# A change to a kernel

A Trainium2 kernel in raw Bass. Each change is traced through the code before it is run; then its result is given, and at the end why.

## The inputs

The reference program's inputs, by name, type and shape:

~~~text
x: float32 [2, 256, 512]
ctx_4096: float32 [2, 512, 512]
L0_attn_Wq: float32 [512, 512]
L0_attn_Wk: float32 [512, 128]
L0_attn_Wv: float32 [512, 128]
L0_attn_Wo: float32 [512, 512]
L0_xattn_Wq: float32 [512, 512]
L0_xattn_bq: float32 [512]
L0_xattn_Wk: float32 [512, 512]
L0_xattn_bk: float32 [512]
L0_ffn_w_gate: float32 [1376, 512]
L0_ffn_w_up: float32 [1376, 512]
L0_ffn_w_down: float32 [512, 1376]
~~~

## The kernel

This version passes the check below. Parts that the changes do not touch are left out, as marked.

~~~python
from contextlib import ExitStack
import numpy as np
import concourse.bass as bass
from concourse import mybir
F32 = mybir.dt.float32
F32R = mybir.dt.float32r
F16 = mybir.dt.float16
BF16 = mybir.dt.bfloat16
ALU = mybir.AluOpType
ACT = mybir.ActivationFunctionType
AX = mybir.AxisListType
P = 128
B, T, D = 2, 256, 512
TT = B * T // P
KD = D // P
HEADS, KV, DH = 32, 8, 16
GROUP = HEADS // KV
NG = B * KV
CTX = 512
PT = CTX // P
INNER = 1376
IT = 11
LAST = INNER - (IT - 1) * P
QK = (HEADS + KV) * DH
QKV = QK + KV * DH
# ... lines 26 to 29 left out
INTER_SCALE = 1.0 / 16
def inner_rows(it):
    return P if it < IT - 1 else LAST
def decoder_layer(nc, x_d, ctx_d, ctxT_d, wqkv_d, wo_d, xwq_d, xwk_d, bq_d, bk_d,
                  gate_d, up_d, down_d, ident_d, mask_d, rope_d, out_d):
    stack = ExitStack()
    with stack:
        def sb(name, shape, dt=F32, where=stack):
            return where.enter_context(nc.sbuf_tensor(name, shape, dt))
        def sem(name):
            return stack.enter_context(nc.semaphore(name))
# ... lines 41 to 44 left out
        wo = sb("wo", [P, KD, D])
# ... lines 46 to 50 left out
        up_q = sb("up_q", [P, KD, INNER], BF16)
# ... lines 52 to 62 left out
        dotp = sb("dotp", [P, 1])
        cvec = sb("cvec", [P, KD + 1])
        vaug = sb("vaug", [P, TT, KV, 2 * DH])
# ... lines 66 to 70 left out
        ones = sb("ones", [P, P])
# ... lines 72 to 76 left out
        part = sb("part", [P, 3, 5])
        tot = sb("tot", [P, 3])
        scl = sb("scl", [P, 3])
        inv = sb("inv", [P, 3])
        out_scale = sb("out_scale", [P, 2])
# ... lines 82 to 89 left out
        down_q = wqkv[:, :, :].rearrange("p a b -> p (a b)").bitcast(BF16)[:, 0:IT * D]
        early = ExitStack()
        stk = sb("stk", [P, 2, HEADS + KV, 4, DH], F32, early)
        qsT = [sb(f"qsT{b}", [P, HEADS // 2, T], F32R, early) for b in range(B)]
        ksT = sb("ksT", [P, KV // 2, B * T], F32R, early)
# ... lines 95 to 99 left out
        ctx_n[0] = sb("ctx_n0", [P, PT, D], F32, late)
        sb("unused", [P, 2 * (HEADS + KV) * 4 * DH - 2 * KD * CTX], F32, late)
# ... lines 102 to 105 left out
        ctx_n[1] = sb("ctx_n1", [P, PT, D], F32, late)
# ... lines 107 to 114 left out
        ps = stack.enter_context(nc.psum_tensor("ps", [P, 8, D], F32))
        x_in = [sem(f"x_in{t}") for t in range(TT)]
        ident_in = sem("ident_in")
        wqkv_in = [sem(f"wqkv_in{k}") for k in range(KD)]
        const_in, xw_in, wo_in, raw_in = (
            sem("const_in"), sem("xw_in"), sem("wo_in"), sem("raw_in"))
        ctxT_in, ctx_in = [sem(f"ctxT_in{b}") for b in range(B)], [sem(f"ctx_in{b}") for b in range(B)]
        m_placed = [sem("m_placed0"), sem("m_placed1")]
        out_stored = sem("out_stored")
        consts_set, bkbc_set, stack_set = sem("consts_set"), sem("bkbc_set"), sem("stack_set")
        dot_ready = sem("dot_ready")
        var_ready, rstd_ready, xn_ready = sem("var_ready"), sem("rstd_ready"), sem("xn_ready")
        xnT_ps, xnT_sb = sem("xnT_ps"), sem("xnT_sb")
        qkv_ps, rope_read, roped_ready, v_sb = (
# ... lines 129 to 136 stand in the diff
        pv_ps, pv_sb, oT_ps, norm_done = sem("pv_ps"), sem("pv_sb"), sem("oT_ps"), sem("norm_done")
        abs_done, inv_ready, pool_whole, dve_whole, tern_ready = (
            sem("abs_done"), sem("inv_ready"), sem("pool_whole"), sem("dve_whole"), sem("tern_ready"))
        tot_ready, dve_step = sem("tot_ready"), sem("dve_step")
        xnb_ready, hT_hi = sem("xnb_ready"), sem("hT_hi")
        gate_ps, up_ps, gate_sb, inter_ready, in_hi_ready, in_lo_ready = (
            sem("gate_ps"), sem("up_ps"), sem("gate_sb"), sem("inter_ready"),
            sem("in_hi_ready"), sem("in_lo_ready"))
        down_ps, out_ready = sem("down_ps"), sem("out_ready")
        def bank(n, width=D):
            return ps[:, n, 0:width]
        def qkv_bank(t):
            return ps[:, 1 + 2 * (t % 2):3 + 2 * (t % 2), :].rearrange("p a b -> p (a b)")
# ... lines 150 to 152 left out
        def st_evacuated(eng, s):
            if s >= 2 * NST:
                wait_side_read(eng, "st", s)
# ... lines 156 to 160 left out
        def st_target(s):
            t, n = divmod(s, NST)
            if n < KV // 2:
                return qsT[t // 2][:, 4 * n:4 * n + 4, (t % 2) * P:(t % 2 + 1) * P]
            return ksT[:, 0:4, t * P:(t + 1) * P]
        def group(i):
            b, g = divmod(i, KV)
            return b, g, g // 2, 64 * (g % 2)
        def chunks(w):
            if w < 2:
                return [(P, k * INNER, INNER) for k in range(KD)]
            quarter = (IT - 1) * D // 4
            return [(P, k * quarter, quarter) for k in range(4)] + [(LAST, (IT - 1) * D, D)]
        def tern_target(w):
            return [gate_q[:, :, :].rearrange("p a b -> p (a b)"),
                    up_q[:, :, :].rearrange("p a b -> p (a b)"), down_q][w]
# ... lines 177 to 179 left out
        def wait_whole(eng, w, c):
            if (w, c) in POOL_CHUNKS:
                eng.wait_ge(pool_whole, POOL_CHUNKS.index((w, c)) + 1)
            else:
                eng.wait_ge(dve_whole, DVE_CHUNKS.index((w, c)) + 1)
        def norm_no(layer, t):
# ... lines 186 to 234 stand in the diff
        def wait_side_read(eng, *piece):
            s, n = side_at[piece]
            eng.wait_ge(side_read[s], n + 1)
        def side_done(*piece):
            return side_read[side_at[piece][0]]
        def whole(eng, unit, w, c):
# ... lines 241 to 245 left out
            unit.tensor_scalar(v, v, inv[0:rows, w:w + 1], ROUND, ALU.mult, ALU.add
# ... lines 247 to 249 left out
        def _(sp):
# ... lines 251 to 260 left out
            raw_k = raw[:, 0:KD * INNER].rearrange("p (k n) -> p k n", k=KD)
# ... lines 262 to 264 left out
            sp.dma_start(wo[:, :, :], wo_d.rearrange("(k p) n -> p k n", p=P)).then_inc(wo_in, 16)
# ... lines 266 to 278 left out
            for i in range(NG):
                place_maxima(i)
                if i == CTX_LOAD:
                    for n in range(2 * NST, TT * NST):
                        wait_side(sp, "st", n)
# ... lines 284 to 288 left out
                if i in DOWN_LOADS:
                    for k in DOWN_LOADS[i]:
                        sp.wait_ge(tern_ready, CH[1] + k + 1)
                        lo = k * INNER // D
                        hi = min((k + 1) * INNER // D, IT - 1)
# ... lines 294 to 299 left out
            sp.wait_ge(sT_ps, NG)
# ... lines 301 to 305 left out
            sp.wait_ge(out_stored, 16 * TT)
        @block.gpsimd
        def _(pool):
            nc.gpsimd.memset(neghalf[:, :], -0.5).then_inc(consts_set, 1)
            nc.gpsimd.memset(ones[:, :], 1.0).then_inc(consts_set, 1)
            nc.gpsimd.memset(neground[:, :], -ROUND).then_inc(consts_set, 1)
            nc.gpsimd.memset(vaug[:, :, :, DH:2 * DH], 1.0).then_inc(consts_set, 1)
# ... lines 313 to 321 left out
            for s in range(2):
                nc.gpsimd.memset(stk[:, s, HEADS:HEADS + KV, 0, 0:1], -1.0).then_inc(stack_set, 1)
# ... lines 324 to 339 left out
            for it in range(NG + 4):
# ... lines 341 to 350 left out
                side(beside(it, 0) + beside(it, 1))
            side(AFTER)
        @block.scalar
        def _(act):
# ... lines 355 to 358 left out
            def tile_T(t):
                act.wait_ge(xnT_ps, t + 1)
                nc.scalar.copy(xnT[:, :, t * P:(t + 1) * P],
                               bank(0).rearrange("p (k q) -> p k q", k=KD)).then_inc(xnT_sb, 1)
            def heads_high(t, e):
                act.wait_ge(roped_ready, 2 * t + e + 1)
                if t >= 2:
                    act.wait_ge(stT_ps, NST * (t - 1))
                else:
                    act.wait_ge(stack_set, 4)
                r = roped[:, t % 2, :].rearrange("p (h d) -> p h d", d=DH)
                s = stk[:, t % 2, :, :, :].bitcast(F32R)
                if e == 0:
                    nc.scalar.copy(s[:, 0:HEADS, 1:3, :],
                                   r[:, 0:HEADS, :].unsqueeze(2).broadcast_to([P, HEADS, 2, DH])
                                   ).then_inc(hi_ready, 1)
                else:
                    nc.scalar.copy(s[:, HEADS:, 1:4:2, :],
                                   r[:, HEADS:, :].unsqueeze(2).broadcast_to([P, KV, 2, DH])
                                   ).then_inc(hi_ready, 1)
            def stacks(t):
                for s in range(NST * t, NST * t + NST):
                    if s % 2 == 0:
                        act.wait_ge(stT_ps, s + 1)
                        nc.scalar.copy(st_target(s), bank(st_bank(s)).rearrange("p (a q) -> p a q", a=4)
                                       ).then_inc(stT_act, 1)
            def sum_abs(w, c):
# ... lines 386 to 393 stand in the diff
                rows, at, n = chunks(w)[c]
                wait_whole(act, w, c)
                act.wait_ge(abs_done, CH[w + 1])
                nc.scalar.activation(tern_target(w)[0:rows, at:at + n], raw[0:rows, at:at + n], ACT.Sign,
                                     bias=neground[0:rows, :]).then_inc(tern_ready, 1)
            def xattn_prob(t):
                act.wait_ge(xnb_ready, t + 1)
                if t >= 2:
                    wait_side(act, "xpT", t - 2)
                nc.scalar.activation(xprob[:, t % 2, :], side_bank("xs", t), ACT.Exp, bias=xnb[:, t:t + 1],
                                     scale=D ** -0.5, accum_out=xsum[:, t:t + 1]).then_inc(side_done("xs", t), 1)
            def ffn_gate(n):
# ... lines 406 to 410 left out
                nc.scalar.mul(gate_s[0:r, n % 2, :], ps[0:r, 0 + n % 2, 0:T], INTER_SCALE).then_inc(gate_sb, 1)
            def ffn_high(n):
# ... lines 413 to 416 left out
                nc.scalar.copy(in_hi[0:r, n % 3, :], inter[0:r, n % 2, :]).then_inc(in_hi_ready, 1)
            def side(pieces):
                for piece in pieces:
                    kind, arg = piece[0], piece[1:]
                    if kind in ("a", "cc", "g", "xpT"):
                        wait_side(act, *piece)
                    if kind == "a":
                        m, half = arg
# ... lines 425 to 434 stand in the diff
                    elif kind == "abs":
                        sum_abs(*arg)
                    elif kind == "tern":
                        ternary(*arg)
                    elif kind == "cc":
                        nc.scalar.copy(ctx_cols[:, :, arg[0] * P:(arg[0] + 1) * P],
                                       side_bank(*piece).rearrange("p (k q) -> p k q", k=KD)
                                       ).then_inc(side_done(*piece), 1)
                    elif kind == "xT":
                        layer, t = arg
                        wait_side(act, *piece)
                        src = side_bank(*piece).rearrange("p (k q) -> p k q", k=KD)
                        if layer == 1:
                            nc.scalar.copy(xnT[:, :, t * P:(t + 1) * P], src).then_inc(side_done(*piece), 1)
                        else:
                            nc.scalar.copy(h_hi[:, :, t * P:(t + 1) * P], src).then_inc(hT_hi, 1)
                    elif kind == "g":
                        b, half = arg
                        for j in range(2):
                            m = 2 * half + j
                            ins = nc.scalar.activation(gT[:, m, b * T:(b + 1) * T],
                                                       side_bank(*piece)[:, j * T:(j + 1) * T],
                                                       ACT.Identity, bias=cvec[:, m:m + 1])
                        ins.then_inc(side_done(*piece), 1)
                    elif kind == "xs":
                        xattn_prob(arg[0])
                    elif kind == "xpT":
                        t = arg[0]
                        if t >= 2:
                            wait_side(act, "xo", t - 2)
                        nc.scalar.copy(xprobT[:, t % 2, :, :], side_bank(*piece).rearrange("p (k q) -> p k q", k=PT)
                                       ).then_inc(side_done(*piece), 1)
                    elif kind == "ffn":
# ... lines 468 to 484 left out
            nc.scalar.copy(ubc[:, :], bank(0)).then_inc(u_sb, 1)
            sum_abs(0, 2)
            sum_abs(0, 3)
            for it in range(NG + 4):
                i = it - 2
                if 0 <= i < NG:
# ... lines 491 to 493 left out
                    nc.scalar.activation(prob[:, i % 2, :], ps[:, 3:6, :].rearrange("p a b -> p (a b)"),
                                         ACT.Exp, scale=DH ** -0.5).then_inc(exp_done, 1)
                side(beside(it, 0))
                i = it - 3
                if 0 <= i < NG:
# ... lines 499 to 501 left out
                    nc.scalar.copy(oT[:, i % 2, :], bank(7, T)).then_inc(pv_sb, 1)
                side(beside(it, 1))
            side(AFTER)
        @block.vector
        def _(dve):
            steps = [0]
            def link(ins):
                steps[0] += 1
                ins.then_inc(dve_step, 1)
                dve.wait_ge(dve_step, steps[0])
            def tile_of(n):
                return n if n < TT else 2 * ((n - TT) // 4) + n % 2
            def stats(n):
                s = n % 2
                link(nc.vector.bn_stats(stat[:, s, :], x[:, tile_of(n), :]))
                link(nc.vector.bn_aggr(mv[:, s, :], stat[:, s, :]))
# ... lines 518 to 520 left out
            def normalise(n, transposed):
# ... lines 522 to 524 left out
                nc.vector.tensor_scalar(xn[:, s, :], x[:, tile_of(n), :], mv[:, s, 0:1], rstd[:, s:s + 1],
                                        ALU.subtract, ALU.mult).then_inc(xn_ready, 1)
            def rotate(t, e):
                lo, hi = (0, HEADS) if e == 0 else (HEADS, HEADS + KV)
# ... lines 529 to 539 stand in the diff
                halves = src[:, 0:nh * DH].rearrange("p (h e d) -> p h e d", e=2, d=DH // 2)
# ... lines 541 to 558 stand in the diff
                r = roped[:, t % 2, :].rearrange("p (h d) -> p h d", d=DH)
                s = stk[:, t % 2, :, :, :]
                w = s.bitcast(F32R)
                if e == 0:
# ... lines 563 to 573 left out
            link(nc.vector.memset(part[:, :, :], 0.0))
            for t in range(TT):
# ... lines 576 to 579 left out
            for t in range(2):
                rotate(t, 0)
                rotate(t, 1)
                heads_low(t, 0)
                heads_low(t, 1)
                if t == 1:
                    stacks(0)
            nc.vector.tensor_tensor_reduce(stat[:, 0, 0:KD], bqk[:, 0, :], bqk[:, 1, :], 1.0, 0.0,
# ... lines 588 to 597 stand in the diff
                dve.wait_ge(abs_done, CH[w + 1])
                nc.vector.tensor_reduce(tot[:, w:w + 1], part[:, w, :], AX.X, ALU.add).then_inc(tot_ready, 1)
            def add_self(t):
                wait_side(dve, "wo", t)
                nc.vector.tensor_tensor(x[:, t, :], x[:, t, :], side_bank("wo", t), ALU.add
                                        ).then_inc(side_done("wo", t), 1)
                wait_side_read(dve, "wo", t)
                stats(norm_no(1, t))
            def before(layer, t):
                n = norm_no(layer, t) - 2
                if n >= TT:
                    wait_side(dve, "xT", 1 + (n - TT) % 4 // 2, tile_of(n))
                else:
                    dve.wait_ge(xnT_ps, n + 1)
# ... lines 612 to 618 stand in the diff
                link(nc.vector.tensor_tensor(xr[:, t:t + 1], xr[:, t:t + 1], cvec[:, KD:KD + 1], ALU.add))
            def x_bias(t):
                c = slice(t, t + 1)
                wait_side(dve, "xs", t)
                link(nc.vector.tensor_reduce(xmx[:, c], side_bank("xs", t), AX.X, ALU.max))
                link(nc.vector.tensor_tensor(xmx[:, c], xmx[:, c], xr[:, c], ALU.add))
                link(nc.vector.tensor_tensor(xnb[:, c], xr[:, c], xmx[:, c], ALU.subtract))
                nc.vector.tensor_scalar(xnb[:, c], xnb[:, c], D ** -0.5, None, ALU.mult).then_inc(xnb_ready, 1)
            def add_cross(t):
                wait_side_read(dve, "xs", t)
                link(nc.vector.reciprocal(xrs[:, t:t + 1], xsum[:, t:t + 1]))
                wait_side(dve, "xo", t)
                nc.vector.scalar_tensor_tensor(out=x[:, t, :], in0=side_bank("xo", t), scalar=xrs[:, t:t + 1],
                                               in1=x[:, t, :], op0=ALU.mult, op1=ALU.add
                                               ).then_inc(side_done("xo", t), 1)
                wait_side_read(dve, "xo", t)
                stats(norm_no(2, t))
            def h_low(t):
                dve.wait_ge(hT_hi, t + 1)
                nc.vector.tensor_tensor(h_lo[:, :, t * P:(t + 1) * P],
                                        side_bank("xT", 2, t).rearrange("p (k q) -> p k q", k=KD),
                                        h_hi[:, :, t * P:(t + 1) * P], ALU.subtract
                                        ).then_inc(side_done("xT", 2, t), 1)
            def ffn(n):
                if n < B * IT:
# ... lines 644 to 649 left out
                    nc.vector.tensor_tensor(inter[0:r, n % 2, :], gate_s[0:r, n % 2, :], ps[0:r, 2 + n % 2, 0:T],
                                            ALU.mult).then_inc(inter_ready, 1)
# ... lines 652 to 654 left out
                if n and n % IT == 0:
                    b = n // IT - 1
                    dve.wait_ge(down_ps, n)
                    for q in range(2):
                        t = 2 * b + q
# ... lines 660 to 675 stand in the diff
                    elif kind == "c":
                        wait_side(dve, *piece)
                        row = rope_tmp[:, 0:D].rearrange("p (k q) -> p k q", k=KD)
                        nc.vector.tensor_tensor(row, side_bank(*piece).rearrange("p (k q) -> p k q", k=KD),
                                                ident[:, :].unsqueeze(1).broadcast_to([P, KD, P]),
# ... lines 681 to 698 stand in the diff
                        add_self(*arg)
                    elif kind == "n2":
                        cross_input(*arg)
                    elif kind == "xs":
                        x_bias(*arg)
                    elif kind == "xo":
                        add_cross(*arg)
                    elif kind == "n3":
                        normalise(norm_no(2, arg[0]), lambda: before(2, arg[0]))
                    elif kind == "xT" and arg[0] == 2:
                        h_low(arg[1])
                    elif kind == "ffn":
                        ffn(*arg)
            dve.wait_ge(consts_set, 4)
            for it in range(NG + 4):
                i = it - 1
                if 0 <= i < NG:
                    dve.wait_ge(mT_ps, i + 1)
# ... lines 717 to 722 stand in the diff
                    dve.wait_ge(oT_ps, i + 1)
                    o = ps[:, 7, T:2 * T].rearrange("p (q h e) -> p q h e", q=2, h=GROUP)
                    link(nc.vector.reciprocal(rden[:, i % 2, :, :], o[:, :, :, DH]))
                    for q in range(2):
                        nc.vector.tensor_tensor(
                            ctx_tok[b][:, q, 4 * DH * g:4 * DH * (g + 1)].rearrange("p (h d) -> p h d", d=DH),
                            o[:, q, :, 0:DH],
                            rden[:, i % 2, q, :].unsqueeze(2).broadcast_to([P, GROUP, DH]),
                            ALU.mult).then_inc(norm_done, 1)
                side(beside(it, 0))
                i = it
                if i < NG:
# ... lines 735 to 737 left out
                    nc.vector.tensor_reduce(mx[:, i % 2, 0, :], bank(0).rearrange("p (h k) -> p h k", h=GROUP),
                                            AX.X, ALU.max).then_inc(max_done, 1)
                    nc.vector.tensor_reduce(mx[:, i % 2, 1, :],
                                            ps[:, 1:3, :].rearrange("p a (h k) -> p (a h) k", h=2),
                                            AX.X, ALU.max).then_inc(max_done, 1)
                side(beside(it, 1))
            side(AFTER)
        @block.tensor
        def _(pe):
            def transpose_tile(to, src):
                for k in range(KD):
                    mm = nc.tensor.transpose(to[:, k * P:(k + 1) * P], src[:, k * P:(k + 1) * P], ident[:, :])
                return mm
# ... lines 751 to 755 left out
            def project(out, t, e):
                lo, hi = ((0, D), (D, QKV))[e]
                for k in range(KD):
                    if t == 0:
                        pe.wait_ge(wqkv_in[k], 16)
                    mm = nc.tensor.matmul(out, xnT[:, k, t * P:(t + 1) * P], wqkv[:, k, lo:hi],
                                          start=(k == 0), stop=(k == KD - 1))
                return mm
            def stack_T(to, s):
                t = s // NST
                for a in range(4):
                    h = 8 * (s - NST * t) + 2 * a
                    mm = nc.tensor.transpose(to[:, a * P:(a + 1) * P],
                                             stk[:, t % 2, h:h + 2, :, :].rearrange("p h c d -> p (h c d)"),
                                             ident[:, :])
                return mm
# ... lines 772 to 775 left out
                        st_evacuated(pe, s - 3)
                    stack_T(bank(st_bank(s)), s).then_inc(stT_ps, 1)
            def side_products(pieces):
                for piece in pieces:
# ... lines 780 to 786 stand in the diff
                        pe.wait_ge(xnT_sb, arg[0] + 1)
                        mm = project(to, arg[0], 0)
                    elif kind == "pk":
                        mm = project(to[:, 0:QKV - D], arg[0], 1)
                    elif kind == "st":
                        n = arg[0]
                        pe.wait_ge(lo_ready, 2 * (n // NST) + 1 + (n % NST) // (NST - 1))
                        mm = stack_T(to, n)
                    elif kind == "a":
                        m, half = arg
                        if m == 0:
                            pe.wait_ge(xw_in, 32)
                        for k in range(KD):
                            mm = nc.tensor.matmul(to[:, 0:T], xwq[:, k, m * P:(m + 1) * P],
                                                  xwk[:, k, half * T:(half + 1) * T],
                                                  start=(k == 0), stop=(k == KD - 1))
                    elif kind == "c":
# ... lines 804 to 816 stand in the diff
                        mm = transpose_tile(to, ctx_tok[t // 2][:, t % 2, :])
                    elif kind == "wo":
                        t = arg[0]
                        wait_side_read(pe, "cc", t)
                        pe.wait_ge(wo_in, 16)
                        for k in range(KD):
                            mm = nc.tensor.matmul(to, ctx_cols[:, k, t * P:(t + 1) * P], wo[:, k, :],
                                                  start=(k == 0), stop=(k == KD - 1))
                    elif kind == "xT":
                        n = norm_no(*arg)
                        pe.wait_ge(xn_ready, n + 1)
                        mm = transpose_tile(to, xn[:, n % 2, :])
                    elif kind == "g":
                        b, half = arg
# ... lines 831 to 837 stand in the diff
                                mm = nc.tensor.matmul(to[:, j * T:(j + 1) * T], amat[:, k, m * P:(m + 1) * P],
                                                      xnT[:, k, b * T:(b + 1) * T],
                                                      start=(k == 0), stop=(k == KD - 1))
                    elif kind == "xs":
# ... lines 842 to 846 left out
                        for m in range(KD):
                            mm = nc.tensor.matmul(to, gT[:, m, t * P:(t + 1) * P], ctxT[b][:, m, :],
                                                  start=(m == 0), stop=(m == KD - 1))
                    elif kind == "xpT":
                        t = arg[0]
                        wait_side_read(pe, "xs", t)
                        mm = transpose_tile(to, xprob[:, t % 2, :])
                    elif kind == "xo":
                        t = arg[0]
                        wait_side_read(pe, "xpT", t)
                        pe.wait_ge(ctx_in[t // 2], 16)
                        for k in range(PT):
                            mm = nc.tensor.matmul(to, xprobT[:, t % 2, k, :], ctx_n[t // 2][:, k, :],
                                                  start=(k == 0), stop=(k == PT - 1))
                    elif kind == "ffn":
# ... lines 862 to 866 left out
                    if piece in side_at:
                        mm.then_inc(side_full[s], 1)
            def ffn_up(n):
                b, it = divmod(n, IT)
                r = inner_rows(it)
                cols = slice(it * P, it * P + r)
                if it == 0:
# ... lines 874 to 879 stand in the diff
                    pe.wait_ge(gate_sb, n - 1)
                for w, where, ready in ((gate_q, 0, gate_ps), (up_q, 2, up_ps)):
                    if n >= 2 and where == 2:
                        pe.wait_ge(inter_ready, n - 1)
                    for k in range(KD):
                        for h in (h_hi, h_lo):
                            mm = nc.tensor.matmul(ps[0:r, where + n % 2, 0:T], w[:, k, cols],
                                                  h[:, k, b * T:(b + 1) * T],
                                                  start=(k == 0 and h is h_hi), stop=(k == KD - 1 and h is h_lo))
                    mm.then_inc(ready, 1)
            def ffn_down(n):
# ... lines 891 to 897 left out
                for q in range(2):
                    for half in (in_hi, in_lo):
                        mm = nc.tensor.matmul(bank(4 + q), half[0:r, n % 3, q * P:(q + 1) * P],
                                              down_q[0:r, it * D:(it + 1) * D],
                                              start=(it == 0 and half is in_hi),
                                              stop=(it == IT - 1 and half is in_lo))
                mm.then_inc(down_ps, 1)
            pe.wait_ge(ident_in, 16)
            tile_T(0)
            for t in range(2):
                pe.wait_ge(xnT_sb, t + 1)
                project(qkv_bank(t)[:, 0:D], t, 0).then_inc(qkv_ps, 1)
                project(qkv_bank(t)[:, D:QKV], t, 1).then_inc(qkv_ps, 1)
# ... lines 911 to 916 left out
            pe.wait_ge(xnT_sb, TT)
            for k in range(KD):
                mm = nc.tensor.matmul(bank(0), bkbc[:, k, :], xwq[:, k, :], start=(k == 0), stop=(k == KD - 1))
            mm.then_inc(u_ps, 1)
            stacks(0)
            stacks(1)
            def scores_by_query(i):
                b, g, gp, base = group(i)
                rows = slice(base, base + 64)
                if i == 0:
                    pe.wait_ge(u_sb, 1)
# ... lines 928 to 934 stand in the diff
                    pe.wait_ge(max_done, 2 * i)
                keys = ksT[rows, gp, b * T:(b + 1) * T]
                tri = maskb[:, :].unsqueeze(1)
                nc.tensor.matmul(bank(0).rearrange("p (h k) -> p h k", h=4), identb[:, :],
                                 tri.broadcast_to([P, 4, P]), start=True, stop=False, skip_group_check=True)
# ... lines 940 to 945 stand in the diff
                    at = 0
                    nc.tensor.matmul(ps[:, 0, h * P:(h + 1) * P], qsT[b][rows, 4 * gp + h, at:at + P],
                                     keys[:, 0:P], start=False, stop=True, skip_group_check=True)
                for h in range(GROUP):
                    at = P
                    mm = nc.tensor.matmul(ps[:, 1 + h // 2, (h % 2) * T:(h % 2 + 1) * T],
                                          qsT[b][rows, 4 * gp + h, at:at + P], keys,
                                          start=False, stop=True, skip_group_check=True)
                mm.then_inc(smax_ps, 1)
            def maxima_T(i):
# ... lines 956 to 961 stand in the diff
                pe.wait_ge(m_placed[i % 2], 32 * (i // 2 + 1))
                if i >= 1:
                    pe.wait_ge(exp_done, i)
# ... lines 965 to 971 left out
            def weighted_values(i):
# ... lines 973 to 977 left out
                for h in range(GROUP):
                    nc.tensor.matmul(ps[32 * h:32 * h + 32, 7, 0:T], vaug[:, 2 * b, g, :],
                                     prob[:, i % 2, h * T:(h + 1) * T], start=True, stop=False,
                                     tile_position=(0, 32 * h))
                for h in range(GROUP):
                    mm = nc.tensor.matmul(ps[32 * h:32 * h + 32, 7, P:T], vaug[:, 2 * b + 1, g, :],
                                          prob[:, i % 2, 4 * T + h * P:4 * T + (h + 1) * P], start=False,
                                          stop=True, tile_position=(0, 32 * h))
                mm.then_inc(pv_ps, 1)
            def output_T(i):
                pe.wait_ge(pv_sb, i + 1)
                for q in range(2):
                    mm = nc.tensor.transpose(ps[:, 7, T + q * P:T + (q + 1) * P], oT[:, i % 2, q * P:(q + 1) * P],
                                             ident[:, :])
                mm.then_inc(oT_ps, 1)
            pe.wait_ge(consts_set, 4)
            for s in range(2 * NST - 3, 2 * NST):
                st_evacuated(pe, s)
            for it in range(NG + 4):
                if 0 <= it - 4 < NG:
# ... lines 998 to 1003 stand in the diff
                if it < NG:
                    scores_by_query(it)
                if 0 <= it - 3 < NG:
                    weighted_values(it - 3)
                side_products(beside(it, 1))
            pe.wait_ge(norm_done, 2 * NG)
            side_products(AFTER)
def kernel(**inputs):
# ... lines 1012 to 1014 left out
    order = [(2 * n + par) * GROUP + h for n in range(KV // 2) for h in range(GROUP) for par in range(2)]
    wq = a["L0_attn_Wq"].reshape(D, HEADS, DH)[:, order].reshape(D, D)
    freq = (1.0 / np.float32(500000.0) ** (np.arange(0, DH, 2, dtype=np.float32) / np.float32(DH))).astype(np.float32)
# ... lines 1018 to 1020 left out
    rope = np.ascontiguousarray(table.reshape(2, P, 2, DH).transpose(1, 0, 2, 3).astype(np.float32))
    mask = np.where(np.arange(P)[None, :] > np.arange(P)[:, None], np.float32(MASKED), np.float32(0)).astype(np.float32)
    arrays = {
# ... lines 1024 to 1026 left out
        "wo": a["L0_attn_Wo"], "xwq": a["L0_xattn_Wq"], "xwk": a["L0_xattn_Wk"],
# ... lines 1028 to 1034 left out
    out = nc.dram_tensor("out_dram", (B, T, D), F32, kind="ExternalOutput").ap()
# ... lines 1036 to 1038 left out
~~~

## The check

Each version is built for the chip and then run in the instruction-level simulator with its race detector on. The run must end, and the outputs must be finite and agree with the reference within bounds. A version can fail by a data race, a semaphore race, a deadlock, NaN or inf, wrong values, a read of memory that it has not written, or a refusal by the build. The simulator fills memory that was never written with NaN and refuses most reads of bytes that still belong to an earlier tile.

## Change 1, to the kernel above

~~~diff
--- before.py
+++ after.py
@@ -129,8 +129,10 @@
             sem("qkv_ps"), sem("rope_read"), sem("roped_ready"), sem("v_sb"))
         hi_ready, lo_ready = sem("hi_ready"), sem("lo_ready")
         stT_ps, stT_act, stT_dve = sem("stT_ps"), sem("stT_act"), sem("stT_dve")
-        side_full = [sem("side_full0"), sem("side_full1")]
-        side_read = [sem("side_read0"), sem("side_read1")]
+        side_full = [sem(f"side_full{s}") for s in range(4)]
+        side_read = [sem(f"side_read{s}") for s in range(4)]
+        column_ps, column_read = sem("column_ps"), sem("column_read")
+        v_act = sem("v_act")
         u_ps, u_sb = sem("u_ps"), sem("u_sb")
         smax_ps, max_done, mT_ps, m_sb = sem("smax_ps"), sem("max_done"), sem("mT_ps"), sem("m_sb")
         sT_ps, exp_done, causal_done = sem("sT_ps"), sem("exp_done"), sem("causal_done")
@@ -186,49 +188,59 @@
             return t if layer == 0 else TT + 4 * (t // 2) + 2 * (layer - 1) + t % 2
         BESIDE = {
             0: ([("pq", 2)], [("a", 0, 0), ("part", 0)]),
-            1: ([("pk", 2), ("lo", 2, 0)], [("sum", 0), ("pq", 3), ("lo", 2, 1), ("whole", 0, 0)]),
-            2: ([("st", 10)], [("pk", 3), ("lo", 3, 0), ("whole", 0, 1)]),
-            3: ([("lo", 3, 1), ("st", 11), ("tern", 0, 0)], [("a", 0, 1), ("whole", 0, 2), ("whole", 0, 3)]),
-            4: ([("st", 12), ("tern", 0, 1)], [("st", 13), ("tern", 0, 2)]),
-            5: ([("st", 14), ("tern", 0, 3)], [("a", 1, 0)]),
-            6: ([("st", 15)], [("a", 1, 1), ("st", 16)]),
-            7: ([("st", 17), ("abs", 1, 0)], [("a", 2, 0), ("st", 18), ("abs", 1, 1)]),
-            8: ([("st", 19)], [("a", 2, 1), ("abs", 1, 2), ("abs", 1, 3), ("part", 1)]),
-            9: ([], [("c",), ("sum", 1), ("whole", 1, 0), ("whole", 1, 1)]),
-            10: ([("dot",), ("tern", 1, 0)], [("a", 3, 0), ("whole", 1, 2), ("whole", 1, 3)]),
-            11: ([("tern", 1, 1)], [("a", 3, 1), ("cc", 0), ("tern", 1, 2)]),
-            12: ([("cc", 1), ("tern", 1, 3)], [("wo", 0)]),
+            1: ([("rot", 2, 0), ("pk", 2), ("hi", 2, 0)], [("pq", 3), ("lo", 2, 0), ("rot", 2, 1), ("hi", 2, 1)]),
+            2: ([("st", 10), ("rot", 3, 0), ("hi", 3, 0)], [("pk", 3), ("lo", 2, 1), ("lo", 3, 0), ("whole", 0, 0)]),
+            3: ([("rot", 3, 1), ("hi", 3, 1), ("st", 11)], [("a", 0, 1), ("lo", 3, 1), ("whole", 0, 1), ("tern", 0, 0), ("whole", 0, 2)]),
+            4: ([("st", 12), ("tern", 0, 1)], [("a", 1, 0), ("st", 13), ("tern", 0, 2), ("whole", 0, 3)]),
+            5: ([("st", 14), ("tern", 0, 3)], [("a", 1, 1), ("st", 15)]),
+            6: ([("st", 16)], [("a", 2, 0), ("st", 17)]),
+            7: ([("st", 18), ("abs", 1, 0)], [("a", 2, 1), ("abs", 1, 1)]),
+            8: ([("st", 19)], [("a", 3, 0), ("abs", 1, 2)]),
+            9: ([("abs", 1, 3)], [("a", 3, 1), ("part", 1)]),
+            10: ([], [("c",), ("whole", 1, 0), ("whole", 1, 1)]),
+            11: ([("tern", 1, 0)], [("cc", 0), ("whole", 1, 2), ("whole", 1, 3), ("tern", 1, 1)]),
+            12: ([("cc", 1), ("tern", 1, 2)], [("wo", 0), ("tern", 1, 3)]),
             13: ([("wo", 1)], [("n2", 0)]),
-            14: ([("xT", 1, 0), ("n2", 1), ("abs", 2, 0)], [("xT", 1, 1), ("abs", 2, 1)]),
-            15: ([("g", 0, 0), ("abs", 2, 2)], [("g", 0, 1), ("abs", 2, 3), ("abs", 2, 4), ("part", 2)]),
-            16: ([("xs", 0)], [("xs", 1), ("sum", 2), ("whole", 2, 0)]),
+            14: ([("xT", 1, 0), ("n2", 1)], [("xT", 1, 1), ("abs", 2, 0)]),
+            15: ([("g", 0, 0), ("abs", 2, 1)], [("g", 0, 1), ("abs", 2, 2), ("abs", 2, 3), ("abs", 2, 4)]),
+            16: ([("xs", 0), ("part", 2)], [("xs", 1), ("whole", 2, 0)]),
             17: ([("xpT", 0)], [("xpT", 1), ("xo", 0), ("whole", 2, 1), ("tern", 2, 0), ("whole", 2, 2)]),
             18: ([("xo", 1), ("n3", 0), ("tern", 2, 1)], [("xT", 2, 0), ("n3", 1), ("whole", 2, 3), ("tern", 2, 2)]),
             19: ([("whole", 2, 4), ("xT", 2, 1)], [("cc", 2), ("tern", 2, 3), ("tern", 2, 4)]),
         }
+        COLUMN_AT = {2: ("sum", 0), 10: ("sum", 1), 11: ("dot",), 16: ("sum", 2)}
+        ST_ON_ACT = (13, 15, 17)
         UP_LOADS, CTX_LOAD, DOWN_LOADS = {3: (0, 1), 4: (2, 3)}, 8, {10: (0, 1), 11: (2, 3)}
         AFTER = [("cc", 3), ("wo", 2),
                  ("ffn", 0), ("wo", 3), ("n2", 2), ("ffn", 1), ("xT", 1, 2), ("n2", 3), ("ffn", 2), ("xT", 1, 3),
                  ("g", 1, 0), ("g", 1, 1), ("ffn", 3), ("xs", 2), ("xs", 3), ("ffn", 4), ("xpT", 2), ("ffn", 5),
                  ("xo", 2), ("xpT", 3), ("ffn", 6), ("n3", 2), ("xo", 3), ("ffn", 7), ("n3", 3), ("xT", 2, 2), ("ffn", 8),
                  ("xT", 2, 3)] + [("ffn", n) for n in range(9, 2 * IT + 1)]
+        COLUMNS = sorted(COLUMN_AT)
+        def column():
+            return ps[:, 2, T:T + 1]
+        def column_no(piece):
+            return [COLUMN_AT[n] for n in COLUMNS].index(piece) + 1
         def beside(it, half):
             return BESIDE[it][half] if it in BESIDE else []
-        in_bank = ("pq", "pk", "st", "a", "c", "dot", "sum", "cc", "wo", "xT", "g", "xs", "xpT", "xo")
-        side_at, used = {}, [0, 0]
-        for it in range(NG + 4):
-            for piece in beside(it, 0) + beside(it, 1):
-                if piece[0] in in_bank:
-                    side_at[piece] = (0, used[0])
-                    used[0] += 1
-        turn = 1
-        for piece in AFTER:
-            if piece[0] in in_bank:
-                side_at[piece] = (turn, used[turn])
-                used[turn] += 1
-                turn = 1 - turn
+        in_bank = ("pq", "pk", "st", "a", "c", "cc", "wo", "xT", "g", "xs", "xpT", "xo")
+        SIDE_BANKS = (6, 7, 0, 1)
+        side_at, used = {}, [0] * len(SIDE_BANKS)
+        def take_banks(pieces, turns):
+            for n, piece in enumerate([p for p in pieces if p[0] in in_bank]):
+                s = turns[n % len(turns)]
+                side_at[piece] = (s, used[s])
+                used[s] += 1
+        take_banks([p for it in range(NG + 1) for half in range(2) for p in beside(it, half)
+                    if (it, half) != (NG, 1)], (0,))
+        take_banks(beside(NG, 1) + [p for it in range(NG + 1, NG + 4) for half in range(2)
+                                    for p in beside(it, half)], (2, 3, 0))
+        take_banks(AFTER, (1, 0))
+        proj_place = up_q[:, :, :].rearrange("p a b -> p (a b)").bitcast(F32)
+        def proj(t):
+            return proj_place[:, (t % 2) * QK:(t % 2 + 1) * QK]
         def side_bank(*piece):
-            return ps[:, 6 + side_at[piece][0], :]
+            return ps[:, SIDE_BANKS[side_at[piece][0]], :]
         def wait_side(eng, *piece):
             s, n = side_at[piece]
             eng.wait_ge(side_full[s], n + 1)
@@ -386,8 +398,8 @@
                 rows, at, n = chunks(w)[c]
                 if c == 0:
                     act.wait_ge(raw_in, 16 * [1, 1 + KD, 2 + 2 * KD][w])
-                    if w == 2:
-                        act.wait_ge(v_sb, TT)
+                    if w == 1:
+                        act.wait_ge(rope_read, 2 * TT)
                 nc.scalar.activation(tern_target(w)[0:rows, at:at + n], raw[0:rows, at:at + n], ACT.Abs,
                                      accum_out=part[0:rows, w, c:c + 1]).then_inc(abs_done, 1)
             def ternary(w, c):
@@ -425,10 +437,17 @@
                         nc.scalar.copy(amat[:, m, half * T:(half + 1) * T], side_bank(*piece)[:, 0:T]
                                        ).then_inc(side_done(*piece), 1)
                     elif kind == "pq":
-                        heads_high(arg[0], 0)
+                        wait_side(act, *piece)
+                        nc.scalar.copy(proj(arg[0])[:, 0:D], side_bank(*piece)).then_inc(side_done(*piece), 1)
                     elif kind == "pk":
-                        heads_high(arg[0], 1)
-                    elif kind == "st" and arg[0] % 2 == 0:
+                        wait_side(act, *piece)
+                        nc.scalar.copy(vaug[:, arg[0], :, 0:DH], side_bank(*piece)[:, KV * DH:2 * KV * DH].rearrange(
+                            "p (h d) -> p h d", h=KV)).then_inc(v_act, 1)
+                        nc.scalar.copy(proj(arg[0])[:, D:QK], side_bank(*piece)[:, 0:KV * DH]
+                                       ).then_inc(side_done(*piece), 1)
+                    elif kind == "hi":
+                        heads_high(*arg)
+                    elif kind == "st" and arg[0] in ST_ON_ACT:
                         wait_side(act, *piece)
                         nc.scalar.copy(st_target(arg[0]), side_bank(*piece).rearrange("p (a q) -> p a q", a=4)
                                        ).then_inc(side_done(*piece), 1)
@@ -529,11 +548,11 @@
                 nh = hi - lo
                 if t < 2:
                     dve.wait_ge(qkv_ps, 2 * t + e + 1)
-                    src, done = qkv_bank(t)[:, lo * DH:], rope_read
+                    src = qkv_bank(t)[:, lo * DH:]
                 else:
                     name = ("pq" if e == 0 else "pk", t)
-                    wait_side(dve, *name)
-                    src, done = side_bank(*name), side_done(*name)
+                    wait_side_read(dve, *name)
+                    src = proj(t)[:, lo * DH:hi * DH]
                     dve.wait_ge(hi_ready, 2 * (t - 2) + e + 1)
                 to = roped[:, t % 2, lo * DH:hi * DH]
                 tmp = rope_tmp[:, lo * DH:hi * DH]
@@ -541,18 +560,15 @@
                 cos = rope[:, t % 2, 0, :].unsqueeze(1).broadcast_to([P, nh, DH])
                 nc.vector.tensor_tensor(to.rearrange("p (h d) -> p h d", d=DH),
                                         src[:, 0:nh * DH].rearrange("p (h d) -> p h d", d=DH), cos, ALU.mult)
-                if e == 1:
+                if e == 1 and t < 2:
                     nc.vector.tensor_copy(vaug[:, t, :, 0:DH], src[:, nh * DH:nh * DH + KV * DH].rearrange(
                         "p (h d) -> p h d", h=KV)).then_inc(v_sb, 1)
                 for half in range(2):
                     sin = rope[:, t % 2, 1, half * 8:half * 8 + 8].unsqueeze(1).broadcast_to([P, nh, DH // 2])
                     ins = nc.vector.tensor_tensor(tmp.rearrange("p (h e d) -> p h e d", e=2, d=DH // 2)[:, :, half, :],
                                                   halves[:, :, 1 - half, :], sin, ALU.mult)
-                ins.then_inc(done, 1)
-                if t < 2:
-                    dve.wait_ge(rope_read, 2 * t + e + 1)
-                else:
-                    wait_side_read(dve, *name)
+                ins.then_inc(rope_read, 1)
+                dve.wait_ge(rope_read, 2 * t + e + 1)
                 nc.vector.tensor_tensor(to, to, tmp, ALU.add).then_inc(roped_ready, 1)
             def heads_low(t, e):
                 dve.wait_ge(hi_ready, 2 * t + e + 1)
@@ -588,10 +604,9 @@
                                            ALU.mult, ALU.add, dotp[:, :]).then_inc(dot_ready, 1)
             stacks(1)
             def scale_of(w):
-                wait_side(dve, "sum", w)
-                nc.vector.tensor_scalar(scl[:, w:w + 1], side_bank("sum", w)[:, 0:1], 1.0 / (D * INNER), None,
-                                        ALU.mult).then_inc(side_done("sum", w), 1)
-                wait_side_read(dve, "sum", w)
+                nc.vector.tensor_scalar(scl[:, w:w + 1], column(), 1.0 / (D * INNER), None,
+                                        ALU.mult).then_inc(column_read, 1)
+                dve.wait_ge(column_read, column_no(("sum", w)))
                 link(nc.vector.tensor_scalar(tot[:, w:w + 1], scl[:, w:w + 1], EPS, None, ALU.add))
                 nc.vector.reciprocal(inv[:, w:w + 1], tot[:, w:w + 1]).then_inc(inv_ready, 1)
             def sum_parts(w):
@@ -612,7 +627,7 @@
             def cross_input(t):
                 normalise(norm_no(1, t), lambda: before(1, t))
                 dve.wait_ge(u_sb, 1)
-                wait_side_read(dve, "dot")
+                dve.wait_ge(column_read, column_no(("dot",)))
                 dve.wait_ge(xn_ready, norm_no(1, t) + 1)
                 link(nc.vector.tensor_tensor_reduce(rope_tmp[:, 0:D], xn[:, norm_no(1, t) % 2, :], ubc[:, :], 1.0,
                                                     0.0, ALU.mult, ALU.add, xr[:, t:t + 1]))
@@ -660,16 +675,24 @@
                         nc.vector.scalar_tensor_tensor(out=x[:, t, :], in0=bank(4 + q), scalar=out_scale[:, 1:2],
                                                        in1=x[:, t, :], op0=ALU.mult, op1=ALU.add
                                                        ).then_inc(out_ready, 1)
+            def take_column(piece):
+                dve.wait_ge(column_ps, column_no(piece))
+                if piece[0] == "dot":
+                    nc.vector.tensor_copy(cvec[:, KD:KD + 1], column()).then_inc(column_read, 1)
+                    return
+                scale_of(piece[1])
+                if piece[1] == 2:
+                    link(nc.vector.tensor_tensor(out_scale[:, 0:1], scl[:, 0:1], scl[:, 1:2], ALU.mult))
+                    link(nc.vector.tensor_scalar(out_scale[:, 1:2], out_scale[:, 0:1], scl[:, 2:3],
+                                                 1.0 / INTER_SCALE, ALU.mult, ALU.mult))
             def side(pieces):
                 for piece in pieces:
                     kind, arg = piece[0], piece[1:]
-                    if kind == "pq":
-                        rotate(arg[0], 0)
-                    elif kind == "pk":
-                        rotate(arg[0], 1)
+                    if kind == "rot":
+                        rotate(*arg)
                     elif kind == "lo":
                         heads_low(*arg)
-                    elif kind == "st" and arg[0] % 2 == 1:
+                    elif kind == "st" and arg[0] not in ST_ON_ACT:
                         wait_side(dve, *piece)
                         nc.vector.tensor_copy(st_target(arg[0]), side_bank(*piece).rearrange("p (a q) -> p a q", a=4)
                                               ).then_inc(side_done(*piece), 1)
@@ -681,18 +704,8 @@
                                                 ALU.mult).then_inc(side_done(*piece), 1)
                         wait_side_read(dve, *piece)
                         link(nc.vector.tensor_reduce(cvec[:, 0:KD], row, AX.X, ALU.add))
-                    elif kind == "dot":
-                        wait_side(dve, *piece)
-                        nc.vector.tensor_copy(cvec[:, KD:KD + 1], side_bank(*piece)[:, 0:1]
-                                              ).then_inc(side_done(*piece), 1)
                     elif kind == "part":
                         sum_parts(*arg)
-                    elif kind == "sum":
-                        scale_of(*arg)
-                        if arg[0] == 2:
-                            link(nc.vector.tensor_tensor(out_scale[:, 0:1], scl[:, 0:1], scl[:, 1:2], ALU.mult))
-                            link(nc.vector.tensor_scalar(out_scale[:, 1:2], out_scale[:, 0:1], scl[:, 2:3],
-                                                         1.0 / INTER_SCALE, ALU.mult, ALU.mult))
                     elif kind == "whole":
                         whole(dve, nc.vector, *arg)
                     elif kind == "wo":
@@ -717,6 +730,8 @@
                     if i >= 2:
                         dve.wait_ge(m_placed[i % 2], 32 * (i // 2))
                     nc.vector.tensor_copy(mT[:, i % 2, :], ps[0:2 * GROUP, 2, 0:P]).then_inc(m_sb, 1)
+                if it in COLUMN_AT:
+                    take_column(COLUMN_AT[it])
                 i = it - 4
                 if 0 <= i < NG:
                     b, g, gp, base = group(i)
@@ -780,7 +795,7 @@
                     kind, arg = piece[0], piece[1:]
                     if piece in side_at:
                         s, n = side_at[piece]
-                        to = ps[:, 6 + s, :]
+                        to = side_bank(*piece)
                         if n >= 1:
                             pe.wait_ge(side_read[s], n)
                     if kind == "pq":
@@ -804,13 +819,6 @@
                         for k in range(KD):
                             mm = nc.tensor.matmul(to, bqbc[:, k, :], xwk[:, k, :],
                                                   start=(k == 0), stop=(k == KD - 1))
-                    elif kind == "dot":
-                        pe.wait_ge(dot_ready, 1)
-                        mm = nc.tensor.matmul(to[:, 0:1], ones[:, :], dotp[:, :], start=True, stop=True)
-                    elif kind == "sum":
-                        w = arg[0]
-                        pe.wait_ge(tot_ready, w + 1)
-                        mm = nc.tensor.matmul(to[:, 0:1], ones[:, :], tot[:, w:w + 1], start=True, stop=True)
                     elif kind == "cc":
                         t = arg[0]
                         pe.wait_ge(norm_done, 2 * KV * (t // 2 + 1))
@@ -831,7 +839,8 @@
                         wait_side_read(pe, "xT", 1, 2 * b)
                         wait_side_read(pe, "xT", 1, 2 * b + 1)
                         wait_side_read(pe, "a", KD - 1, 1)
-                        wait_side_read(pe, "dot")
+                        wait_side_read(pe, "c")
+                        pe.wait_ge(column_read, column_no(("dot",)))
                         for j in range(2):
                             m = 2 * half + j
                             for k in range(KD):
@@ -874,6 +883,9 @@
                     for t in (2 * b, 2 * b + 1):
                         wait_side_read(pe, "xT", 2, t)
                 if n == 0:
+                    for s in (2, 3):
+                        pe.wait_ge(side_read[s], used[s])
+                    pe.wait_ge(column_read, len(COLUMNS))
                     pe.wait_ge(tern_ready, CH[2])
                     pe.wait_ge(exp_done, NG)
                 if n >= 2:
@@ -928,7 +940,7 @@
                     pe.wait_ge(rope_read, 4)
                     pe.wait_ge(v_sb, 2)
                 if i == KV:
-                    pe.wait_ge(v_sb, TT)
+                    pe.wait_ge(v_act, 2)
                     for s in range(2 * NST, 4 * NST):
                         st_evacuated(pe, s)
                 if i >= 1:
@@ -940,6 +952,8 @@
                 for n in (1, 2):
                     if n == 2 and i >= 1:
                         pe.wait_ge(m_sb, i)
+                        if i in COLUMN_AT:
+                            pe.wait_ge(column_read, column_no(COLUMN_AT[i]))
                     nc.tensor.matmul(bank(n).rearrange("p (h k) -> p h k", h=2)[:, :, P:2 * P], identb[:, :],
                                      tri.broadcast_to([P, 2, P]), start=True, stop=False, skip_group_check=True)
                 for h in range(GROUP):
@@ -956,6 +970,14 @@
                 pe.wait_ge(max_done, 2 * (i + 1))
                 nc.tensor.transpose(ps[0:2 * GROUP, 2, 0:P], mx[:, i % 2, :, :].rearrange("p q h -> p (q h)"),
                                     ident[:, :]).then_inc(mT_ps, 1)
+            def column_sum(piece):
+                if piece[0] == "dot":
+                    pe.wait_ge(dot_ready, 1)
+                    terms = dotp[:, :]
+                else:
+                    pe.wait_ge(tot_ready, piece[1] + 1)
+                    terms = tot[:, piece[1]:piece[1] + 1]
+                nc.tensor.matmul(column(), ones[:, :], terms, start=True, stop=True).then_inc(column_ps, 1)
             def scores_by_key(i):
                 b, g, gp, base = group(i)
                 rows = slice(base, base + 64)
@@ -998,6 +1020,8 @@
                     output_T(it - 4)
                 if 0 <= it - 1 < NG:
                     maxima_T(it - 1)
+                if it in COLUMN_AT:
+                    column_sum(COLUMN_AT[it])
                 if 0 <= it - 2 < NG:
                     scores_by_key(it - 2)
                 side_products(beside(it, 0))
~~~

### Trace

1. The hunks, in order.
- Semaphores: four `side_full`/`side_read`, plus `column_ps`, `column_read`, `v_act`.
- Schedule: new `BESIDE`, `COLUMN_AT = {2, 10, 11, 16}`, `ST_ON_ACT`, side banks 6, 7, 0, 1. `proj` is an F32 view of `up_q`, and `column()` is `ps[:, 2, T:T+1]`.
- `sum_abs`: the wait on `v_sb` at w=2 becomes `rope_read` 8 at w=1.
- Scalar side: `pq`/`pk` copy to `proj` and `vaug`, `hi` becomes a piece, `st` is split by `ST_ON_ACT`.
- `rotate`: reads `proj` for t>=2, and `rope_read` counts every call.
- `scale_of`, `cross_input`, `take_column`, vector `side`, vector loop: sums and dot leave the side bank for the column.
- Tensor: `to = side_bank`, old `dot`/`sum` removed, new waits in `g`, in ffn n=0 and in `scores_by_query`, and `column_sum` after `maxima_T`.

2. `proj` space and lifetime. `up_q` holds 4*1376 bf16 = 11008 bytes. Two halves of QK = 640 F32 take 5120 bytes, so they fit without growth. The scalar engine writes `[0:D]` in `pq` and `[D:QK]` in `pk`, and `rotate` waits `wait_side_read(dve, *name)` for each. Does the Abs output of w=1 overwrite it early? `act.wait_ge(rope_read, 2 * TT)` asks for 8, and `rotate` runs eight times with one increment each. That closes it.

3. `down_q` lies over `wqkv`, and the wait on `v_sb` at w=2 is gone. Could Abs of w=2 meet projections? The scalar engine itself has waited `side_full` for `pk` 3, so the last projection had completed. Closed by `wait_side(act, *piece)` in the `pk` branch.

4. `vaug`: tiles 0 and 1 come from the vector engine (`v_sb` 2), tiles 2 and 3 from the scalar engine (`v_act` 2). The tensor engine waits `v_sb` 2 at i=0 and `v_act` 2 at i=8, before values of batch 1. These writes cover `0:DH`, while the Pool memset covers `DH:2*DH`. Closed.

5. Rotation order. Iteration 1: `rot 2,0` needs the `pq 2` read (iteration 0) and `hi_ready` 1. `hi 2,0` needs `roped_ready` 5, and `lo 2,0` needs `hi_ready` 5. Iteration 2: `rot 3,0` needs `hi_ready` 3, then come `lo 2,1` and `lo 3,0`. Iteration 3: `rot 3,1`, `hi 3,1`, `lo 3,1`. Piece `st 10` waits `lo_ready` 5, `st 14` waits 6, `st 15` waits 7, `st 19` waits 8, all supplied in that order. No cycle here.

6. Evacuation split. Pieces 13, 15, 17 go to the scalar engine, the other seven to the vector engine through `not in ST_ON_ACT`; each increments `side_read` once. Piece 19 is in half 0 of iteration 8, before `scores_by_query(8)` waits for it. Closed.

7. Banks 0 and 1 as side banks. The second `take_banks` starts at (16, 1): `xs 1` bank 0, `xpT 0` bank 1, `xpT 1` bank 6, `xo 0` bank 0, `xo 1` bank 1, `xT 2,0` bank 6, `xT 2,1` bank 0, `cc 2` bank 1. The last maxima in banks 0 and 1 have been read, since `maxima_T(15)` waits `max_done` 32. The ffn at n=0 waits `pe.wait_ge(side_read[s], used[s])` for s=2 and 3, three each. Closed.

8. Loads. SP at i=10 wants `tern_ready` 5 and 6; `tern 1,0` and `tern 1,1` run in iteration 11. At i=11 it wants 7 and 8, given in iteration 12. `place_maxima(12)` is first needed by `scores_by_key(12)` in iteration 14. The up loads at 3 and 4 want `tern_ready` up to 4 if their unprinted waits follow the same form, and that count is reached in iteration 5, before placement 5 is needed in iteration 7.

9. The column and bank 2. `maxima_T(it-1)` transposes into `ps[0:2*GROUP, 2, 0:P]` and increments `mT_ps`. The vector engine then copies it with `m_sb`, while `column_sum` writes `ps[:, 2, T:T+1]` waiting only `tot_ready` or `dot_ready`. Does anything put that write after the copy? No printed wait on `m_sb` precedes it; `pe.wait_ge(m_sb, i)` comes later, in `scores_by_query`. The bytes are disjoint, and the transpose is finished and never accumulates further, so clearing bits harms nothing. Yet the Trainium skill's PSUM page says that a TensorE write and a VectorE read of one bank and quadrant at once raise a collision, even at disjoint columns. This stays a possible overlap at iterations 2, 10, 11 and 16, depending on timing.

10. Column reuse. `scores_by_query(i)` for i = 2, 10, 11 waits `column_read` 1, 2, 3 before bank 2 is overwritten, and ffn n=0 waits for 4. Closed.

11. Who supplies the operand of each column, and when? The vector order within one iteration is the mT copy, `take_column(COLUMN_AT[it])`, normalisation, `side(beside(it, 0))`, maxima, `side(beside(it, 1))`. The tensor order is `output_T`, `maxima_T`, `column_sum`, `scores_by_key`, side products.
- it=2: needs `tot_ready` 1, from `("part", 0)` in (0, 1). Available.
- it=10: needs 2, from `("part", 1)` in (9, 1), whose Abs chunks end in (9, 0). Available.
- it=11: `dot_ready` 1 comes from before the loop. Available.
- it=16: needs 3. The piece `("part", 2)` stands in `16: ([("xs", 0), ("part", 2)], ...)`, half 0 of the same iteration.

12. Following iteration 16 by hand. The tensor engine passes `maxima_T(15)` and reaches `column_sum(("sum", 2))`, which executes `pe.wait_ge(tot_ready, piece[1] + 1)` with value 3. The semaphore is 2. The vector engine copies mT for i=15, then enters `take_column`, which executes `dve.wait_ge(column_ps, column_no(piece))`. `COLUMNS` is [2, 10, 11, 16], so the value is 4, while `column_ps` is 3.
The third increment of `tot_ready` is the `tensor_reduce(tot[:, w:w + 1], ...).then_inc(tot_ready, 1)` of `sum_parts(2)`. It is reached only from the vector `side(beside(16, 0))`, later in that queue. Could another engine supply it? `part` appears only in the vector `side`, and no other printed line increments `tot_ready`. The fourth `column_ps` increment is only on the matmul behind the tensor wait. Each engine waits for the other on every schedule.

13. The removed code did not have this cycle: `("part", 2)` was in (15, 1) and `("sum", 2)` in (16, 1). The part moved one half later while the sum moved ahead of both halves of iteration 16.

14. Weighing. The cycle of step 12 is certain. The bank overlap of step 9 could be met earlier, at iteration 2, but needs the one-column write and the short copy to coincide, or a check of banks by order alone. The forecast is a hang at iteration 16, with the bank conflict as the lesser alternative.

Verdict before the run: it deadlocks (chance of passing: 2 in 100).

### Result

The version failed with a data race.

~~~text
PsumBankConflict: PSUM bank conflict (core 0): DVE READ(ps) and the earlier PE WRITE(ps) both use PSUM bank 2, partitions 0-31, and nothing orders them: the earlier instruction is PE instruction #117 and engine DVE is only synchronized with PE instructions through #116.
Prior Instruction I-1566 :  PE Matmult wait:S[tot_ready]>=1 out=[dt.float32@ps_set+1280:[[4096, 128], [1, 1]]] in=[dt.float32@tot_set:[[3, 128], [1, 1]], dt.float32@ones_set:[[128, 128], [1, 128]]] start_tensor_calc=True stop_tensor_calc=True tile_size=(128, 128) tile_position=(0, 0)  update:S[column_ps]++1
Current Instruction I-794 : DVE TensorCopy wait:S[mT_ps]>=2 out=[dt.float32r@mT_set+128:[[256, 8], [1, 128]]] in=[dt.float32@ps_set+1024:[[4096, 8], [1, 128]]]  update:S[m_sb]++1
~~~

## Trying a fix

Step 9: DVE's `mT_ps` 2 copy and PE #117, the `tot_ready` 1 matmul, share bank 2 unordered. `m_sb` at `it` before each column supplies the order at all four. Step 12's cycle remains, so `("part", 2)` is moved ahead of iteration 16, into half (15, 1), behind the last `abs`.

~~~diff
--- before.py
+++ after.py
@@ -203,6 +203,6 @@
             13: ([("wo", 1)], [("n2", 0)]),
             14: ([("xT", 1, 0), ("n2", 1)], [("xT", 1, 1), ("abs", 2, 0)]),
-            15: ([("g", 0, 0), ("abs", 2, 1)], [("g", 0, 1), ("abs", 2, 2), ("abs", 2, 3), ("abs", 2, 4)]),
-            16: ([("xs", 0), ("part", 2)], [("xs", 1), ("whole", 2, 0)]),
+            15: ([("g", 0, 0), ("abs", 2, 1)], [("g", 0, 1), ("abs", 2, 2), ("abs", 2, 3), ("abs", 2, 4), ("part", 2)]),
+            16: ([("xs", 0)], [("xs", 1), ("whole", 2, 0)]),
             17: ([("xpT", 0)], [("xpT", 1), ("xo", 0), ("whole", 2, 1), ("tern", 2, 0), ("whole", 2, 2)]),
             18: ([("xo", 1), ("n3", 0), ("tern", 2, 1)], [("xT", 2, 0), ("n3", 1), ("whole", 2, 3), ("tern", 2, 2)]),
@@ -1022,4 +1022,5 @@
                     maxima_T(it - 1)
                 if it in COLUMN_AT:
+                    pe.wait_ge(m_sb, it)
                     column_sum(COLUMN_AT[it])
                 if 0 <= it - 2 < NG:
~~~

At iteration `it` the copy of maxima `it - 1` raises `m_sb` to `it`. It needs only `mT_ps` at `it`, raised just before, and older placements, so the new wait adds no cycle. The moved part raises `tot_ready` to 3 before iteration 16; its Abs chunks need no later DVE piece. The remaining risk lies in unprinted waits and in a further race over reused banks or `up_q` that the first stop hid. Chance of passing: 84 in 100.

The patched version passed the check.

The run confirms that both hunks together pass; neither was tested alone, and the patched version was not run on a chip. The wait cures the race by making the copy finish before the column write. It gives up that overlap and also holds back the products queued behind the column. The moved part takes away the order that `tot_ready` 3 gave at iteration 16, so the new wait is needed there too.

## Why change 1 failed

The deciding rule goes by bank and partitions, not by bytes: the Trainium skill's PSUM page states it for bank × quadrant. `mT_ps` covers the transpose but not the matmul that follows it. Before the change the sum went to a side bank guarded by `side_read`, away from bank 2.

The second fault is a circular wait: a value needed at the head of an iteration cannot come from a piece queued behind that wait.

A chip can be harmed: the page reports `PSUM_COLLISION` and wrong reads for overlapping accesses. Whether the two overlap here was not run.

The trace in hindsight. Step 9 found the pair, but called it "a possible overlap", "depending on timing", and step 14 ranked it as "the lesser alternative". Step 14 named "a check of banks by order alone" as one way to fail, but still ranked the pair below the deadlock. The message says "nothing orders them", so the missing edge at iteration 2 is enough, and it is met fourteen iterations before iteration 16.

Step 9 also wrongly lists iteration 16. In the failing version `column_sum` waits there for `tot_ready` 3, which DVE gives only after its mT copy, so that pair cannot overlap.

The cycle of step 12 follows from the printed waits, though no run reached it. The patched version does not have it: `("part", 2)` stands in the second half of iteration 15, ahead of the column.

To carry over. When a small result moves into a PSUM bank already in use, check that every read or write by another engine in the same bank and partition quadrants is ordered before or after the new matmul, even at disjoint columns. A missing order found early outranks a certain deadlock many iterations later.
